# Interleaving the TensorE row transposes and score matmuls of the next tile with the pooling matmuls of the previous tile, with new ScalarE and TensorE schedule points

A Trainium2 kernel in raw Bass, reviewed for correctness before it was run.

## The reference

~~~python
import numpy as np
import jax
import jax.numpy as jnp
def _softmax(x, axis=-1):
    return jax.nn.softmax(x, axis=axis)
def _gelu(x):
    return jax.nn.gelu(x, approximate=True)
def _silu(x):
    return jax.nn.silu(x)
def _sigmoid(x):
    return jax.nn.sigmoid(x)
def _layernorm(x, axis=-1, eps=1e-05):
    m = jnp.mean(x, axis=axis, keepdims=True)
    v = jnp.var(x, axis=axis, keepdims=True)
    return (x - m) / jnp.sqrt(v + eps)
def _scatter_add(tgt, idx, src, axis=0):
    return tgt.at[idx].add(src)
def _segment_sum(src, seg, n):
    return jax.ops.segment_sum(src, seg, n)
kernel_name = 'mk_rec_standalone_d1_rec_r8_a6d737'
def setup_inputs(seed: int=0):
    np.random.seed(seed)
    _w = jnp.asarray
    def _rec_inputs():
        import jax
        import jax.numpy as jnp
        _rk = jax.random.key(seed)
        r_x = -0.000112629 + 1.00026 * jax.random.normal(jax.random.fold_in(_rk, 1), (1024, 50, 300), jnp.float32)
        r_label_embedding = -1.64977e-06 + 0.999867 * jax.random.normal(jax.random.fold_in(_rk, 2), (1024, 200, 300), jnp.float32)
        return (r_x, r_label_embedding)
    r_x, r_label_embedding = _rec_inputs()
    def _L0_rec_setup():
        import jax, jax.numpy as jnp
        import numpy as np
        E, U, C, T, N, B, K = (300, 300, 4, 8, 50, 512, 200)
        P = E * (E - 1) // 2
        PAD = jnp.float32(-2 ** 32 + 1)
        def _attn_pool(x, mask, w_a, b_a, w_b):
            score = jnp.exp((x @ w_a + b_a) @ w_b)
            score = jnp.where(mask == 0, PAD, score)
            p = jax.nn.softmax(score, axis=1)
            return jnp.einsum('bne,bn->be', x, p[..., 0])
        key = jax.random.key(seed)
        ks = jax.random.split(key, 20)
        s = 0.02
        return {'x': jax.random.normal(ks[0], (B, N, E), jnp.float32), 'label_embedding': jax.random.normal(ks[1], (B, K, U), jnp.float32), 'w1': jax.random.normal(ks[2], (E, T), jnp.float32) * s, 'b1': jnp.zeros((T,), jnp.float32), 'w2': jax.random.normal(ks[3], (T, 1), jnp.float32) * s, 'w3': jax.random.normal(ks[4], (E, T), jnp.float32) * s, 'b3': jnp.zeros((T,), jnp.float32), 'w4': jax.random.normal(ks[5], (T, 1), jnp.float32) * s, 'w5': jax.random.normal(ks[6], (2 * E, E), jnp.float32) * s, 'b5': jnp.zeros((E,), jnp.float32), 'w6': jax.random.normal(ks[7], (E, E), jnp.float32) * s, 'b6': jnp.zeros((E,), jnp.float32), 'w7': jax.random.normal(ks[8], (P, E), jnp.float32) * s, 'b7': jnp.zeros((E,), jnp.float32), 'w8': jax.random.normal(ks[9], (2 * E, U), jnp.float32) * s, 'b8': jnp.zeros((U,), jnp.float32), 'v': jax.random.uniform(ks[10], (E, C), jnp.float32)}
    _L0_rec_all = _L0_rec_setup()
    _L0_rec_in = {k: v for k, v in _L0_rec_all.items() if k in ('w1', 'b1', 'w2', 'w3', 'b3', 'w4', 'w5', 'b5', 'w6', 'b6', 'w7', 'b7', 'w8', 'b8', 'v')}
    del _L0_rec_all
    return {'r_x': r_x, 'r_label_embedding': r_label_embedding, 'L0_rec_w1': _L0_rec_in['w1'], 'L0_rec_b1': _L0_rec_in['b1'], 'L0_rec_w2': _L0_rec_in['w2'], 'L0_rec_w3': _L0_rec_in['w3'], 'L0_rec_b3': _L0_rec_in['b3'], 'L0_rec_w4': _L0_rec_in['w4'], 'L0_rec_w5': _L0_rec_in['w5'], 'L0_rec_b5': _L0_rec_in['b5'], 'L0_rec_w6': _L0_rec_in['w6'], 'L0_rec_b6': _L0_rec_in['b6'], 'L0_rec_w7': _L0_rec_in['w7'], 'L0_rec_b7': _L0_rec_in['b7'], 'L0_rec_w8': _L0_rec_in['w8'], 'L0_rec_b8': _L0_rec_in['b8'], 'L0_rec_v': _L0_rec_in['v']}
def reference(r_x, r_label_embedding, L0_rec_w1, L0_rec_b1, L0_rec_w2, L0_rec_w3, L0_rec_b3, L0_rec_w4, L0_rec_w5, L0_rec_b5, L0_rec_w6, L0_rec_b6, L0_rec_w7, L0_rec_b7, L0_rec_w8, L0_rec_b8, L0_rec_v):
    import jax
    import jax.numpy as jnp
    def _L0_rec_ref(x, label_embedding, w1, b1, w2, w3, b3, w4, w5, b5, w6, b6, w7, b7, w8, b8, v):
        import jax, jax.numpy as jnp
        import numpy as np
        E, U, C, T, N, B, K = (300, 300, 4, 8, 50, 512, 200)
        P = E * (E - 1) // 2
        PAD = jnp.float32(-2 ** 32 + 1)
        def _attn_pool(x, mask, w_a, b_a, w_b):
            score = jnp.exp((x @ w_a + b_a) @ w_b)
            score = jnp.where(mask == 0, PAD, score)
            p = jax.nn.softmax(score, axis=1)
            return jnp.einsum('bne,bn->be', x, p[..., 0])
        mask = jnp.sign(jnp.sum(jnp.abs(x), axis=2))[..., None]
        q1 = _attn_pool(x, mask, w1, b1, w2)
        q2 = _attn_pool(x, mask, w3, b3, w4)
        h = jnp.concatenate([q1, q2], axis=1) @ w5 + b5
        f6 = h @ w6 + b6
        iu, ju = jnp.triu_indices(E, k=1)
        g = (v @ v.T)[iu, ju]
        cross = h[:, iu] * h[:, ju] * g
        f7 = cross @ w7 + b7
        out8 = jnp.concatenate([f6, f7], axis=1) @ w8 + b8
        return jnp.einsum('bu,bku->bk', out8, label_embedding)
    y = _L0_rec_ref(r_x, r_label_embedding, L0_rec_w1, L0_rec_b1, L0_rec_w2, L0_rec_w3, L0_rec_b3, L0_rec_w4, L0_rec_w5, L0_rec_b5, L0_rec_w6, L0_rec_b6, L0_rec_w7, L0_rec_b7, L0_rec_w8, L0_rec_b8, L0_rec_v)
    return y
_drawn_inputs = setup_inputs
def setup_inputs(seed=0):
    import zlib
    import numpy as np
    out = dict(_drawn_inputs(seed))
    spreads = {'L0_rec_b1': (0.0, 0.8),
     'L0_rec_b3': (0.0, 0.8),
     'L0_rec_b5': (0.0, 0.1),
     'L0_rec_b6': (0.0, 0.1),
     'L0_rec_b7': (0.0, 0.1),
     'L0_rec_b8': (0.0, 0.1)}
    factors = {'L0_rec_w1': 8.0, 'L0_rec_w2': 8.0, 'L0_rec_w3': 8.0, 'L0_rec_w4': 8.0}
    for name, (base, spread) in spreads.items():
        noise = np.random.default_rng([zlib.crc32(name.encode()), seed]).standard_normal(out[name].shape)
        drawn = base * np.exp(spread * noise) if base else spread * noise
        out[name] = jnp.asarray(drawn.astype(out[name].dtype))
    for name, factor in factors.items():
        out[name] = (out[name] * factor).astype(out[name].dtype)
    return out
~~~

## The kernel before

This version passed the check below.

Parts that the change does not touch are left out, as marked.

~~~python
from contextlib import ExitStack
import concourse.bass as bass
from concourse import mybir
F32 = mybir.dt.float32
U32 = mybir.dt.uint32
BF16 = mybir.dt.bfloat16
F32R = mybir.dt.float32r
ALU = mybir.AluOpType
ACT = mybir.ActivationFunctionType
AX = mybir.AxisListType
P = 128
PAD = float(-2 ** 32 + 1)
def rec_kernel(nc, x, label, w1, b1, w2, w3, b3, w4, w5, b5, w6, b6, w7, b7, w8, b8, v, out):
    B, N, E = x.shape
    K = label.shape[1]
    HID = w1.shape[1]
    VC = v.shape[1]
    PAIRS = E * (E - 1) // 2
    NBT = B // P
    CHUNKS = [(c * P, min(P, E - c * P)) for c in range((E + P - 1) // P)]
    NCH = len(CHUNKS)
    UB = P // 2
    T = N // 2
    NS = B // UB
    XSLOTS = 3
    XPRE, XBODY, XLOOPS = 4, 6, 2
    XPOST = NS - XPRE - XBODY * XLOOPS
    MAX_AT, NORM_AT = 3, 12
    EXP_AT, OUT_AT = 3, 5
    TURN_AT, LATE_AT = 18, 4
    FOLD_AT = 13
    PE_STEPS = (3, 7)
    TPE = 4
    TDV = T - TPE
    TURNED_AT = (6, 8, 10, 12)
    HALVES = ((0, (T + 1) // 2), ((T + 1) // 2, T))
    DG, AG = 4, 1
    DGS, AGS = -(-TDV // DG), -(-T // AG)
    assert TPE % 2 == 0 and AGS % 2 == 1 and XBODY % 6 == 0 and XPRE % 2 == 0
    KB = 13
    BLK = P * KB
    NBLK = (PAIRS + BLK - 1) // BLK
    LASTP = (PAIRS - (NBLK - 1) * BLK) // KB
    assert LASTP * KB == PAIRS - (NBLK - 1) * BLK
    TB = 3
    BODY = 2 * TB
    LOOPS = (NBLK - 1) // BODY
    REST = NBLK - BODY * LOOPS
    assert NBLK % 2 == 1 and NBLK % TB == 0 and REST % 2 == 1
    GROUPS = [(0, 3), (3, 3), (6, 2)]
    NB = max(n for _, n in GROUPS)
    WC = 4
    SPLIT = (3, 2, 1)
    PAIRS_BY = 11
    OUT8_BY = 6
    KNEXT = 10
    LR = 10
    LC = K // LR
    LSLOTS = 5
    assert LC % LSLOTS == 0
    row_start = [i * (E - 1) - i * (i - 1) // 2 for i in range(E)]
    ctx = ExitStack()
    with ctx:
        def sb(name, shape, dt=F32):
            return ctx.enter_context(nc.sbuf_tensor(name, shape, dt))
        def sem(name):
            return ctx.enter_context(nc.semaphore(name))
        stream = sb("stream", [P, 2 * T * E])
        w7ring = sb("w7ring", [P, 2 * KB * E])
        cross = sb("cross", [P, 2 * NB * BLK])
        xslot = [stream[:, 0:T * E], stream[:, T * E:2 * T * E], w7ring[:, 0:T * E]]
        xslot = [a.rearrange("p (t e) -> p t e", e=E) for a in xslot]
        lslot = [stream[:, k * LR * E:(k + 1) * LR * E].rearrange("p (r e) -> p r e", e=E)
                 for k in range(LSLOTS)]
        w7blk = [w7ring[:, k * KB * E:(k + 1) * KB * E] for k in range(2)]
        cblk = [cross[:, k * NB * BLK:(k + 1) * NB * BLK].rearrange("p (b c) -> p b c", c=BLK)
                for k in range(2)]
        at = [0]
        def take(cols, end):
            at[0] += cols
# ... lines 81 to 97 left out
        onehot = take(UB, 2 * NB * BLK)
        rowT = take(2 * NCH * P, 2 * NB * BLK).rearrange("p (k c) -> p k c", k=2)
        ucol = take(2 * NCH, 2 * NB * BLK)
        cT = [sb(f"cT{k}", [P, NB * P]) for k in range(TB)]
        cHL = [sb(f"cHL{k}", [P, 2, NB * P], F32R) for k in range(TB)]
# ... lines 103 to 130 left out
        gflat = nc.dram_tensor("g_flat", [1, PAIRS], F32, kind="Internal").ap()
        dots = [small[:, k, :, 0:TDV] for k in range(XSLOTS)]
        expo = [small[:, k, :, T:2 * T] for k in range(XSLOTS)]
        prob = [small[:, k, :, 2 * T:3 * T] for k in range(XSLOTS)]
# ... lines 135 to 141 left out
        bank = [ctx.enter_context(nc.psum_tensor(f"bank{k}", [P, 512], F32)) for k in range(8)]
        acc = bank[0:NB]
        turned = bank[3:3 + TB]
        side = bank[6:8]
        absolutes = bank[2:4]
        turning = bank[4:6]
        SCORES = 384
        small_in = sem("small_in")
# ... lines 150 to 155 left out
        g_in = sem("g_in")
        x_in = [sem(f"x_in{k}") for k in range(XSLOTS)]
        half_used = sem("half_used")
        dots_done = sem("dots_done")
        abs_done = sem("abs_done")
        row_turned = sem("row_turned")
        rowT_out = sem("rowT_out")
        row_scored = sem("row_scored")
        exp_done = sem("exp_done")
        max_done = sem("max_done")
        prob_raw = sem("prob_raw")
        prob_done = sem("prob_done")
        weights_done = sem("weights_done")
        pool_out = sem("pool_out")
        fold_mm = sem("fold_mm")
        fold_ev = sem("fold_ev")
# ... lines 172 to 191 left out
        STEPS = (1, 2)
        CH_BT = sum(STEPS)
        SMALL_LOADS = 3 * 2 + 2 + 2
        W_LOADS = 5 * 2 + 3 + 2 * NCH
        FOLD = 6 * NCH + 1
        def at_tile(t, m):
            return t[:, m, :] if isinstance(m, int) else t[:, bass.ds(m, 1), :].rearrange("p o e -> p (o e)")
        x_v = x.rearrange("(s b) (f t) e -> s (b f) (t e)", b=UB, f=2)
        label_v = label.rearrange("(m p) (c r) e -> m p c (r e)", p=P, r=LR)
# ... lines 201 to 203 left out
        class Tile:
            def __init__(self, i, k):
# ... lines 206 to 211 left out
                self.second = isinstance(i, int) and k == 1
            def prev(self, d):
                return Tile(self.i, self.k - d)
        def chain_under(tile):
# ... lines 216 to 231 left out
        def _(sp):
# ... lines 233 to 242 left out
            sp.dma_start(w1T[:, 1, E:E + 1], col(b3)).then_inc(small_in, 16)
            sp.dma_start(xslot[0], x_v[0]).then_inc(x_in[0], 16)
            rows_in(w6nat, w6, w_in)
            rows_in(w8a, w8[0:E, :], w_in)
# ... lines 247 to 249 left out
            for k, b in ((B5, b5), (B8, b8), (B7, b7)):
                sp.dma_start(brow[32 * k:32 * k + 1, :], row(b)).then_inc(w_in, 16)
            for k, b in enumerate((b5, b6)):
                for c, (o, n) in enumerate(CHUNKS):
                    sp.dma_start(bcol[0:n, k, c:c + 1], col(b)[o:o + n, :],
                                 allow_slow_non_contiguous=True).then_inc(w_in, 16)
            for n in range(1, XSLOTS):
                sp.dma_start(xslot[n], x_v[n]).then_inc(x_in[n], 16)
            sp.wait_ge(set_ev, 7 + NCH)
            share = -(-(E - 1) // (NS - XSLOTS))
            for n in range(XSLOTS, NS):
                sp.wait_ge(half_used, 2 * (n - XSLOTS + 1))
                sp.dma_start(xslot[n % XSLOTS], x_v[n]).then_inc(x_in[n % XSLOTS], 16)
                for i in range((n - XSLOTS) * share, min((n - XSLOTS + 1) * share, E - 1)):
                    sp.dma_start(gflat[:, row_start[i]:row_start[i + 1]],
# ... lines 265 to 270 left out
            sp.dma_start(gcol[0:LASTP, NBLK - 1, :],
                         gflat[:, full:PAIRS].rearrange("o (p k) -> (o p) k", k=KB)).then_inc(g_in, 16)
            sp.wait_ge(half_used, 2 * NS)
            sp.wait_ge(w7_in[1], 48)
            for c in range(LSLOTS):
# ... lines 276 to 285 left out
        def _(pool):
# ... lines 287 to 299 left out
            for tile in pooling_tiles(pool):
                pool.wait_ge(prob_done, tile.n + 1)
                for h, (t0, t1) in enumerate(HALVES):
                    if not tile.first:
                        pool.wait_ge(half_used, tile.n * 2 + (h - 1))
                    nc.gpsimd.tensor_tensor(
                        weights[h],
                        prob[tile.slot][:, :, t0:t1].rearrange("p h t -> p t h").unsqueeze(3).to_broadcast(
                            [P, t1 - t0, 2, UB]),
                        onehot.unsqueeze(1).unsqueeze(1).to_broadcast([P, t1 - t0, 2, UB]),
# ... lines 310 to 316 left out
        def _(pe):
            pe.wait_ge(consts, 6)
            pe.wait_ge(small_in, 16 * SMALL_LOADS)
            for hd in range(2):
                for c, (o, n) in enumerate(CHUNKS):
                    mm = pe.transpose(bank[2 + hd][0:HID, o:o + n], w1nat[0:n, hd, c, :], ident[0:n, 0:n])
                mm.then_inc(set_mm, 1)
            for c, (o, n) in enumerate(CHUNKS):
                mm = pe.transpose(bank[4][0:VC, o:o + n], vnat[0:n, c, :], ident[0:n, 0:n])
            mm.then_inc(set_mm, 1)
            pe.wait_ge(set_ev, 3)
            pe.wait_ge(vconsts, 3)
            for hd in range(2):
                pe.matmul(bank[6 + hd][:, 0:E + 1], w2bc[:, hd, :], w1T[:, hd, :],
                          start=True, stop=True).then_inc(set_mm, 1)
            for c, (o, n) in enumerate(CHUNKS):
                pe.matmul(bank[2 + c][0:n, 0:E], vT[:, o:o + n], vT, start=True, stop=True).then_inc(set_mm, 1)
            for c, (o, n) in enumerate(CHUNKS):
                for hd in range(2):
                    mm = pe.matmul(bank[5][0:n, 2 * c + hd:2 * c + hd + 1], w1T[:, hd, o:o + n],
                                   w2sb[:, hd:hd + 1], start=True, stop=True)
            mm.then_inc(set_mm, 1)
            def tturn(dst, src):
                for c, (o, n) in enumerate(CHUNKS):
                    mm = pe.transpose(dst[0:n, c * P:(c + 1) * P], src[:, o:o + n], ident[:])
                return mm
# ... lines 343 to 345 left out
            def rows_mm(dst, lhs, rhs, bias, nlhs):
                mm = spread_row(dst, bias)
                for q in range(nlhs):
                    n = CHUNKS[q % NCH][1]
                    mm = pe.matmul(dst[:, 0:E], lhs(q)[0:n, :], rhs[0:n, q, :], start=False, stop=(q == nlhs - 1))
                return mm
            def chain(m, s, step):
                if step == 0:
                    pe.wait_ge(pool_out, m * 2 + s + 1)
                pe.wait_ge(chain_ev, m * CH_BT + s + step)
                dst = side[step % 2]
                if step == 0:
                    mm = tturn(dst, flat[:, s, :])
                else:
                    pools = lambda q: turnT[:, q % NCH, q // NCH, :]
                    rows_mm(dst, pools, w5sb, B5, 2 * NCH)
                    mm = rows_mm(side[0], pools, w568, B_OUT, 2 * NCH)
                mm.then_inc(chain_mm, 1)
            def fold_weights():
                pe.wait_ge(w_in, 16 * W_LOADS)
                fold = bank[4:8]
                steps = iter(range(FOLD))
                def fold_step(made):
                    j = next(steps)
                    if max(made, j - len(fold) + 1) > 0:
                        pe.wait_ge(fold_ev, max(made, j - len(fold) + 1))
                    return fold[j % len(fold)]
                for c, (o, n) in enumerate(CHUNKS):
                    dst = fold_step(0)
                    for q, (oq, nq) in enumerate(CHUNKS):
                        mm = pe.transpose(dst[0:n, oq:oq + nq], w6nat[0:nq, q, o:o + n], ident[0:nq, 0:nq])
                    mm.then_inc(fold_mm, 1)
                for q, (oq, nq) in enumerate(CHUNKS):
                    dst = fold_step(NCH)
                    for c, (o, n) in enumerate(CHUNKS):
                        mm = pe.matmul(dst[0:nq, 0:E], w6T[0:n, c, oq:oq + nq], w8a[0:n, c, :],
                                       start=(c == 0), stop=(c == NCH - 1))
                    mm.then_inc(fold_mm, 1)
                for hd in range(2):
                    for c, (o, n) in enumerate(CHUNKS):
                        dst = fold_step(0)
                        for q, (oq, nq) in enumerate(CHUNKS):
                            mm = pe.transpose(dst[0:n, oq:oq + nq], w5sb[0:nq, hd * NCH + q, o:o + n],
                                              ident[0:nq, 0:nq])
                        mm.then_inc(fold_mm, 1)
                for hd in range(2):
                    for q, (oq, nq) in enumerate(CHUNKS):
                        dst = fold_step(4 * NCH)
                        for c, (o, n) in enumerate(CHUNKS):
                            mm = pe.matmul(dst[0:nq, 0:E], w5T[0:n, hd, c, oq:oq + nq], w68[0:n, c, :],
                                           start=(c == 0), stop=(c == NCH - 1))
                        mm.then_inc(fold_mm, 1)
                dst = fold_step(2 * NCH)
                pe.matmul(dst[0:1, 0:E], ones[32 * B8:32 * B8 + 1, 0:1], brow[32 * B8:32 * B8 + 1, :],
                          start=True, stop=False)
                for k, w in ((0, w68), (1, w8a)):
                    for c, (o, n) in enumerate(CHUNKS):
                        mm = pe.matmul(dst[0:1, 0:E], bcol[0:n, k, c:c + 1], w[0:n, c, :], start=False,
                                       stop=(k == 1 and c == NCH - 1))
                mm.then_inc(fold_mm, 1)
                pe.wait_ge(fold_ev, FOLD)
            def score_rows(tile):
                n = tile.n * TPE
                pe.wait_ge(x_in[tile.slot], tile.landed)
                for r in range(TPE + 1):
                    if r < TPE:
                        if not (tile.first and r < 2):
                            pe.wait_ge(rowT_out, n + (r - 1))
                        mm = tturn(turning[r % 2], xslot[tile.slot][:, TDV + r, :])
                        mm.then_inc(row_turned, 1)
                    if r == 1 and not (tile.first or tile.second):
                        pe.wait_ge(pool_out, tile.n - 1)
                    if r:
                        pe.wait_ge(rowT_out, n + r)
                        o = SCORES + 2 * (r - 1)
                        for c, (_, w) in enumerate(CHUNKS):
                            mm = pe.matmul(bank[tile.half][:, o:o + 2],
                                           rowT[0:w, (r - 1) % 2, c * P:(c + 1) * P],
                                           ucol[0:w, 2 * c:2 * c + 2], start=(c == 0), stop=(c == NCH - 1))
                        mm.then_inc(row_scored, 1)
            def pool_rows(tile):
                steps = chain_under(tile)
                for h, (t0, t1) in enumerate(HALVES):
                    pe.wait_ge(weights_done, tile.n * 2 + (h + 1))
                    for t in range(t0, t1):
                        mm = pe.matmul(bank[tile.half][:, 0:E], weights[h][:, t - t0],
                                       xslot[tile.slot][:, t, :], start=(t == 0), stop=(t == T - 1))
                        if t in PE_STEPS and steps:
                            chain(*steps.pop(0))
                    mm.then_inc(half_used, 1)
                assert not steps
            pe.wait_ge(set_ev, 7 + NCH)
            for tile in pooling_tiles(pe):
                score_rows(tile)
                if tile.first:
                    fold_weights()
                else:
                    pool_rows(tile.prev(1))
            pool_rows(Tile(0, NS - 1))
            for step in range(STEPS[1]):
                chain(NBT - 1, 1, step)
            loads = [0, 0]
            for g, (b0, nb) in enumerate(GROUPS):
                blk0, tile0 = g * NBLK, g * NBLK * KB
                def turn(blk, k):
                    if k == 0:
                        pe.wait_ge(c_ready, blk[0] + (blk0 + blk[1] + 1))
                    q = (tile0 + blk[1] * KB + k) % TB
                    for b in range(nb):
                        mm = pe.transpose(turned[q][:, b * P:(b + 1) * P],
                                          cblk[(blk0 + blk[1]) % 2][:, b, k:BLK:KB], ident[:])
                    mm.then_inc(turned_done, 1)
                def contract(blk, i, k, landed, np_):
                    slot, q = (blk0 + blk) % 2, (tile0 + blk * KB + k) % TB
                    last = blk == NBLK - 1 and k == KB - 1
                    chunk = split_chunk(g, k)
                    if k == 0:
                        pe.wait_ge(w7_in[slot], landed)
                    if chunk is not None and k % WC == 0:
                        pe.wait_ge(wL_done, i * (BODY * SPLIT[g]) + (chunks0[g] + blk * SPLIT[g] + chunk + 1))
                    pe.wait_ge(cT_done, i * (BODY * KB) + (tile0 + blk * KB + k + 1))
                    if chunk is None:
                        passes = [(cT[q], w7blk[slot][:, k * E:(k + 1) * E])]
                    else:
                        wb, r = wHL[(chunks0[g] + blk * SPLIT[g] + chunk) % 2], k % WC
                        wh, wl = wb[:, 0, r * E:(r + 1) * E], wb[:, 1, r * E:(r + 1) * E]
                        passes = [(cHL[q][:, 0], wh), (cHL[q][:, 0], wl), (cHL[q][:, 1], wh)]
                    for j, (lhs, rhs) in enumerate(passes):
                        if j == 2:
                            pe.wait_ge(cL_done, i * (BODY * WC * SPLIT[g])
                                       + (WC * (chunks0[g] + blk * SPLIT[g]) + k + 1))
                        for b in range(nb):
                            mm = pe.matmul(acc[b][:, 0:E], lhs[0:np_, b * P:(b + 1) * P], rhs[0:np_, :],
                                           start=False, stop=last and j == len(passes) - 1)
                            if k == KB - 3 and j == 0 and b == 0:
                                mm.then_inc(c_used, 1)
                    if last:
                        mm.then_inc(acc_done, 1)
                    elif k == KB - 1:
                        mm.then_inc(w7_used, 1)
                    elif chunk is not None and k % WC == WC - 1:
                        mm.then_inc(split_used, 1)
                if g == 0:
                    pe.wait_ge(chain_ev, CH_BT * NBT)
                else:
                    pe.wait_ge(f7_out, b0)
                for b in range(nb):
# ... lines 493 to 499 left out
                s0, s1 = blk0 % 2, (blk0 + 1) % 2
                def tile_step(i, blk, k, landed, np_):
                    ahead = blk * KB + k + 2
                    if not isinstance(i, int) or ahead < NBLK * KB:
                        turn((i * BODY, ahead // KB), ahead % KB)
                    contract(blk, i, k, landed, np_)
                with pe.Fori(0, LOOPS) as i:
                    for blk in range(BODY):
                        for k in range(KB):
                            tile_step(i, blk, k, (i * (BODY // 2) + (loads[(s0, s1)[blk % 2]] + blk // 2 + 1)) * 16, P)
                for blk in range(NBLK - REST, NBLK):
                    slot = (s0, s1)[blk % 2]
                    for k in range(KB):
                        if blk < NBLK - 1:
                            tile_step(0, blk, k, 16 * (loads[slot] + blk // 2 + 1), P)
                        else:
                            tile_step(0, blk, k, 16 * (loads[slot] + blk // 2 + 2), LASTP)
                loads[s0] += NBLK // 2 + 2
                loads[s1] += NBLK // 2
                for b in range(nb):
                    e = 2 * (b0 + b)
                    pe.wait_ge(f7_out, b0 + b + 1)
                    if e:
                        pe.wait_ge(end_ev, e)
                    tturn(side[0], flat[:, b, :]).then_inc(end_mm, 1)
                    pe.wait_ge(end_ev, e + 1)
                    pe.matmul(side[1][:, 0:E], ident[:], out8[:, b0 + b, :], start=True, stop=False)
                    for c, (_, n) in enumerate(CHUNKS):
                        mm = pe.matmul(side[1][:, 0:E], turn1[0:n, c, :], w8b[0:n, c, :],
                                       start=False, stop=(c == NCH - 1))
                    mm.then_inc(end_mm, 1)
        @block.scalar
        def _(act):
            def cp(dst, src):
                return nc.scalar.activation(dst, src, ACT.Copy)
            def absolute(tile, t):
                grp, r = t // AG, t % AG
                if r == 0 and not (tile.first and grp < 2):
                    act.wait_ge(abs_done, tile.n * AGS + (grp - 1))
                ins = nc.scalar.activation(absolutes[(tile.half + grp) % 2 * AG + r][:, 0:E],
                                           xslot[tile.slot][:, t, :], ACT.Abs,
                                           accum_out=absum[:, tile.slot, t:t + 1])
                if r == AG - 1 or t == T - 1:
                    ins.then_inc(abs_done, 1)
            def turned_row(tile, r):
                n = tile.n * TPE
                act.wait_ge(row_turned, n + (r + 1))
                if not (tile.first and r < 2):
                    act.wait_ge(row_scored, n + (r - 1))
                full, w = (NCH - 1) * P, CHUNKS[-1][1]
                cp(rowT[:, r % 2, 0:full], turning[r % 2][:, 0:full])
                cp(rowT[0:w, r % 2, full:], turning[r % 2][0:w, full:NCH * P]).then_inc(rowT_out, 1)
            def exps(tile):
                act.wait_ge(row_scored, (tile.n + 1) * TPE)
                of_pe = bank[tile.half][:, SCORES:SCORES + 2 * TPE].rearrange("p (t h) -> p h t", h=2)
                for hd in range(2):
                    nc.scalar.activation(expo[tile.slot][:, hd, TDV:T], of_pe[:, hd], ACT.Exp,
                                         bias=ubc[:, hd, E:E + 1])
                act.wait_ge(dots_done, (tile.n + 1) * (2 * DGS))
                for hd in range(2):
                    ins = nc.scalar.activation(expo[tile.slot][:, hd, 0:TDV], dots[tile.slot][:, hd, :], ACT.Exp,
                                               bias=ubc[:, hd, E:E + 1])
                ins.then_inc(exp_done, 1)
            def softexp(tile):
                k = tile.slot
                act.wait_ge(max_done, tile.n + 1)
                for hd in range(2):
# ... lines 567 to 569 left out
            def turned_out(dst3, src):
                cp(dst3[:, 0:NCH - 1], src[:, 0:(NCH - 1) * P].rearrange("p (c b) -> p c b", b=P))
                n = CHUNKS[-1][1]
                return cp(dst3[0:n, NCH - 1], src[0:n, (NCH - 1) * P:NCH * P])
            def pools_turned(src, s):
                for c, (_, n) in enumerate(CHUNKS):
                    ins = cp(turnT[0:n, c, :, s * UB:(s + 1) * UB],
                             src[0:n, c * P:(c + 1) * P].rearrange("p (h b) -> p h b", h=2))
                return ins
            def chain_out(m, s, step):
                act.wait_ge(chain_mm, m * CH_BT + (s + step + 1))
                src = side[step % 2]
                if step == 0:
                    ins = pools_turned(src, s)
                else:
                    cp(at_tile(h_all, m), src[:, 0:E])
                    ins = cp(at_tile(out8, m), side[0][:, 0:E])
                ins.then_inc(chain_ev, 1)
            def pools_out(m, s):
                act.wait_ge(half_used, m * 4 + (2 * s + 2))
                cp(flat[:, s, :], bank[s][:, 0:E]).then_inc(pool_out, 1)
            def fold_outs():
                fold = bank[4:8]
                places = [w6T[0:n, c, :] for c, (_, n) in enumerate(CHUNKS)]
                places += [w68[0:n, c, :] for c, (_, n) in enumerate(CHUNKS)]
                places += [w5T[0:n, hd, c, :] for hd in range(2) for c, (_, n) in enumerate(CHUNKS)]
                places += [w568[0:n, hd * NCH + c, :] for hd in range(2) for c, (_, n) in enumerate(CHUNKS)]
                places += [brow[32 * B_OUT:32 * B_OUT + 1, :]]
                for j, place in enumerate(places):
                    act.wait_ge(fold_mm, j + 1)
                    cp(place, fold[j % len(fold)][0:place.shape[0], 0:E]).then_inc(fold_ev, 1)
                    yield
            full = (NBLK - 1) * BLK
            w7_v = w7[0:full, :].rearrange("(n p k) e -> n p (k e)", p=P, k=KB)
            w7_last = w7[full:PAIRS, :].rearrange("(p k) e -> p (k e)", k=KB)
            def load(slot, blk):
                act.dma_start(w7blk[slot], w7_v[blk] if isinstance(blk, int) else
                              w7_v[bass.ds(blk, 1)].rearrange("o p c -> (o p) c")).then_inc(w7_in[slot], 16)
            def load_last(slot):
                cut = LASTP // 16 * 16
                act.dma_start(w7blk[slot][0:cut], w7_last[0:cut]).then_inc(w7_in[slot], 16)
                act.dma_start(w7blk[slot][cut:LASTP], w7_last[cut:LASTP]).then_inc(w7_in[slot], 16)
            act.wait_ge(set_ev, 7 + NCH)
            fold_out = fold_outs()
            for tile in pooling_tiles(act):
                before = [] if tile.first else [tile.prev(1)]
                chains = chain_under(before[0]) if before else []
                late = chain_under(tile.prev(2))[1:] if before and not before[0].first else []
                if before:
                    exps(before[0])
                act.wait_ge(x_in[tile.slot], tile.landed)
                for t in range(T):
                    absolute(tile, t)
                    if tile.first and t >= FOLD_AT:
                        next(fold_out)
                    if tile.second and t == EXP_AT + 1:
                        for _ in fold_out:
                            pass
                    if t == EXP_AT and before:
                        softexp(before[0])
                    if t == LATE_AT and late:
                        chain_out(*late[0])
                    if t in TURNED_AT:
                        turned_row(tile, TURNED_AT.index(t))
                    if t == OUT_AT and before and not before[0].first:
                        pools_out(tile.prev(2).m, tile.half)
                    if t == TURN_AT and chains:
                        chain_out(*chains[0])
            exps(Tile(0, NS - 1))
            softexp(Tile(0, NS - 1))
            chain_out(NBT - 2, 1, 1)
            pools_out(NBT - 1, 0)
            load(0, 0)
            for step in chain_under(Tile(0, NS - 1)):
                chain_out(*step)
            pools_out(NBT - 1, 1)
            for step in range(STEPS[1]):
                chain_out(NBT - 1, 1, step)
            act.wait_ge(g_in, 32)
            loads = [0, 0]
            for g, (b0, nb) in enumerate(GROUPS):
                blk0, tile0, used = g * NBLK, g * NBLK * KB, g * (NBLK - 1)
                s0, s1 = blk0 % 2, (blk0 + 1) % 2
                def scaled(tiles, blk, k, gblk, np_):
                    act.wait_ge(turned_done, tiles + (tile0 + blk * KB + k + 1))
                    q = (tile0 + blk * KB + k) % TB
                    dst = cT[q] if split_chunk(g, k) is None else cHL[q][:, 0]
                    nc.scalar.activation(dst[0:np_, 0:nb * P], turned[q][0:np_, 0:nb * P], ACT.Copy,
                                         scale=gblk[0:np_, k:k + 1]).then_inc(cT_done, 1)
                def w7_high(i, blk, chunk, landed, np_=P):
                    c = chunks0[g] + blk * SPLIT[g] + chunk
                    if chunk == 0:
                        act.wait_ge(w7_in[(blk0 + blk) % 2], landed)
                    if c > 0:
                        act.wait_ge(split_used, i * (BODY * SPLIT[g]) + c)
                    nc.scalar.activation(wHL[c % 2][0:np_, 0, :],
                                         w7blk[(blk0 + blk) % 2][0:np_, chunk * WC * E:(chunk + 1) * WC * E],
                                         ACT.Copy).then_inc(wH_done, 1)
                def w7_highs(i, blk, k, landed, np_=P, np_next=P):
                    if k % WC == 1 and k // WC + 1 < SPLIT[g]:
                        w7_high(i, blk, k // WC + 1, None, np_)
                    if k == KNEXT and landed is not None:
                        w7_high(i, blk + 1, 0, landed, np_next)
                l0, l1 = 16 * loads[s0], 16 * loads[s1]
                w7_high(0, 0, 0, l0 + 16)
                with act.Fori(0, LOOPS) as i:
                    for blk in range(BODY):
                        for k in range(KB):
                            scaled(i * (BODY * KB), blk, k, at_tile(gcol, i * BODY + blk), P)
# ... lines 679 to 683 left out
                for blk in range(NBLK - REST, NBLK):
                    for k in range(KB):
                        scaled(0, blk, k, gcol[:, blk, :], P if blk < NBLK - 1 else LASTP)
                        nxt = blk + 1
                        landed = (l0, l1)[nxt % 2] + 16 * (nxt // 2 + (1 if nxt < NBLK - 1 else 2))
                        w7_highs(0, blk, k, landed if nxt < NBLK else None,
                                 P if blk < NBLK - 1 else LASTP, P if blk < NBLK - 2 else LASTP)
                        if k == 2:
                            act.wait_ge(w7_used, used + blk + 1)
# ... lines 693 to 710 left out
        def _(dve):
# ... lines 712 to 715 left out
            for hd in range(2):
                dve.wait_ge(set_mm, hd + 1)
                nc.vector.tensor_copy(w1T[:, hd, 0:E], bank[2 + hd][0:HID, 0:E]).then_inc(set_ev, 1)
            dve.wait_ge(set_mm, 3)
            nc.vector.tensor_copy(vT, bank[4][0:VC, 0:E]).then_inc(set_ev, 1)
            for hd in range(2):
                dve.wait_ge(set_mm, 4 + hd)
                nc.vector.tensor_copy(ubc[:, hd, :], bank[6 + hd][:, 0:E + 1]).then_inc(set_ev, 1)
            for c, (o, n) in enumerate(CHUNKS):
                dve.wait_ge(set_mm, 6 + c)
                nc.vector.tensor_copy(gram[0:n, c, :], bank[2 + c][0:n, 0:E]).then_inc(set_ev, 1)
            dve.wait_ge(set_mm, 6 + NCH)
            full, n = 2 * (NCH - 1), CHUNKS[-1][1]
            nc.vector.tensor_copy(ucol[:, 0:full], bank[5][:, 0:full]).then_inc(set_ev, 1)
            nc.vector.tensor_copy(ucol[0:n, full:], bank[5][0:n, full:2 * NCH]).then_inc(set_ev, 1)
            dve.wait_ge(set_ev, 7 + NCH)
            SWAP = [q ^ 1 for q in range(32)]
            def score_row(tile, q):
                hd, t = q // TDV, q % TDV
                grp, r = hd * DGS + t // DG, t % DG
                if r == 0 and not (tile.first and grp < 2):
                    dve.wait_ge(dots_done, tile.n * (2 * DGS) + (grp - 1))
                ins = nc.vector.scalar_tensor_tensor(
                    out=products[:, grp % 2, r, :], in0=xslot[tile.slot][:, t, :], scalar=1.0,
                    in1=ubc[:, hd, 0:E], op0=ALU.mult, op1=ALU.mult,
                    accum_out=dots[tile.slot][:, hd, t:t + 1])
                if r == DG - 1 or t == TDV - 1:
                    ins.then_inc(dots_done, 1)
            LINKS = 8
# ... lines 745 to 749 left out
            def maxima(n, k):
                dve.wait_ge(exp_done, n + 1)
                dve.wait_ge(abs_done, (n + 1) * AGS)
                linked(nc.vector.tensor_scalar(masked[:, k, :], absum[:, k, :], 0.0, None, ALU.is_equal), n, 1)
                carry()
                for hd in range(2):
# ... lines 756 to 761 left out
                linked(nc.vector.tensor_tensor(maxi[k], maxi[k], maxo[k], ALU.max), n, 5)
                nc.vector.tensor_scalar(nmax[k], maxi[k], -1.0, None, ALU.mult).then_inc(max_done, 1)
            def normalise(n, k):
                dve.wait_ge(prob_raw, n + 1)
# ... lines 766 to 771 left out
            for tile in pooling_tiles(dve):
                dve.wait_ge(x_in[tile.slot], tile.landed)
                for q in range(2 * TDV):
                    score_row(tile, q)
                    if not tile.first and q == MAX_AT:
                        maxima(tile.prev(1).n, tile.prev(1).slot)
                    if not tile.first and q == NORM_AT:
                        normalise(tile.prev(1).n, tile.prev(1).slot)
            maxima(NS - 1, (NS - 1) % XSLOTS)
            normalise(NS - 1, (NS - 1) % XSLOTS)
            def label_row(m, j, q):
                c, r = q // LR, q % LR
# ... lines 784 to 828 left out
            dve.wait_ge(g_stored, 16 * (E - 1))
            dve.wait_ge(half_used, 2 * NS - 1)
            for r in range(len(rows_of(0))):
                pair_row(0, 0, r)
# ... lines 833 to 890 left out
_ORDER = ["r_x", "r_label_embedding"] + ["L0_rec_" + n for n in
          ("w1", "b1", "w2", "w3", "b3", "w4", "w5", "b5", "w6", "b6", "w7", "b7", "w8", "b8", "v")]
def kernel(**inputs):
# ... lines 894 to 898 left out
    for name in _ORDER:
        a = np.ascontiguousarray(inputs[name])
        arrays[f"in_{name}"] = a
        args.append(nc.dram_tensor(f"in_{name}", a.shape, mybir.dt.from_np(a.dtype), kind="ExternalInput").ap())
    users, labels = inputs["r_label_embedding"].shape[:2]
    args.append(nc.dram_tensor("scores", (users, labels), F32, kind="ExternalOutput").ap())
# ... lines 905 to 908 left out
~~~

## The change

TensorE used to turn and score the four rows of a tile in one block, stalling on ScalarE's copies, before it pooled the previous tile. The change splits that block into `turn_row` and `score_row` and places them between the 25 pooling matmuls, so the round trip through ScalarE hides under pooling work. ScalarE's copies of the turned rows move later in its tile, the first tile gets its own earlier points, and the second chain step moves to the end of pooling. The arithmetic is meant to stay the same.

~~~diff
--- before.py
+++ after.py
@@ -26,14 +26,16 @@
     XPRE, XBODY, XLOOPS = 4, 6, 2
     XPOST = NS - XPRE - XBODY * XLOOPS
     MAX_AT, NORM_AT = 3, 12
     EXP_AT, OUT_AT = 3, 5
-    TURN_AT, LATE_AT = 18, 4
+    TURN_AT, LATE_AT = 15, 4
+    TURNED0_AT = (5, 7, 9, 11)
     FOLD_AT = 13
-    PE_STEPS = (3, 7)
+    PE_STEPS = (3, 24)
     TPE = 4
     TDV = T - TPE
-    TURNED_AT = (6, 8, 10, 12)
+    ROW_AT, SCORE_AT = (1, 5, 9, 13), (4, 8, 12, 16)
+    TURNED_AT = (14, 17, 19, 21)
     HALVES = ((0, (T + 1) // 2), ((T + 1) // 2, T))
     DG, AG = 4, 1
     DGS, AGS = -(-TDV // DG), -(-T // AG)
     assert TPE % 2 == 0 and AGS % 2 == 1 and XBODY % 6 == 0 and XPRE % 2 == 0
@@ -403,46 +405,53 @@
                         mm = pe.matmul(dst[0:1, 0:E], bcol[0:n, k, c:c + 1], w[0:n, c, :], start=False,
                                        stop=(k == 1 and c == NCH - 1))
                 mm.then_inc(fold_mm, 1)
                 pe.wait_ge(fold_ev, FOLD)
-            def score_rows(tile):
-                n = tile.n * TPE
-                pe.wait_ge(x_in[tile.slot], tile.landed)
-                for r in range(TPE + 1):
-                    if r < TPE:
-                        if not (tile.first and r < 2):
-                            pe.wait_ge(rowT_out, n + (r - 1))
-                        mm = tturn(turning[r % 2], xslot[tile.slot][:, TDV + r, :])
-                        mm.then_inc(row_turned, 1)
-                    if r == 1 and not (tile.first or tile.second):
-                        pe.wait_ge(pool_out, tile.n - 1)
-                    if r:
-                        pe.wait_ge(rowT_out, n + r)
-                        o = SCORES + 2 * (r - 1)
-                        for c, (_, w) in enumerate(CHUNKS):
-                            mm = pe.matmul(bank[tile.half][:, o:o + 2],
-                                           rowT[0:w, (r - 1) % 2, c * P:(c + 1) * P],
-                                           ucol[0:w, 2 * c:2 * c + 2], start=(c == 0), stop=(c == NCH - 1))
-                        mm.then_inc(row_scored, 1)
-            def pool_rows(tile):
+            def turn_row(tile, r):
+                if r == 0:
+                    pe.wait_ge(x_in[tile.slot], tile.landed)
+                if not (tile.first and r < 2):
+                    pe.wait_ge(rowT_out, tile.n * TPE + (r - 1))
+                tturn(turning[r % 2], xslot[tile.slot][:, TDV + r, :]).then_inc(row_turned, 1)
+            def score_row(tile, r):
+                pe.wait_ge(rowT_out, tile.n * TPE + (r + 1))
+                if r == 0 and not (tile.first or tile.second):
+                    pe.wait_ge(pool_out, tile.n - 1)
+                o = SCORES + 2 * r
+                for c, (_, w) in enumerate(CHUNKS):
+                    mm = pe.matmul(bank[tile.half][:, o:o + 2], rowT[0:w, r % 2, c * P:(c + 1) * P],
+                                   ucol[0:w, 2 * c:2 * c + 2], start=(c == 0), stop=(c == NCH - 1))
+                mm.then_inc(row_scored, 1)
+            def pool_rows(tile, scored):
                 steps = chain_under(tile)
                 for h, (t0, t1) in enumerate(HALVES):
                     pe.wait_ge(weights_done, tile.n * 2 + (h + 1))
                     for t in range(t0, t1):
                         mm = pe.matmul(bank[tile.half][:, 0:E], weights[h][:, t - t0],
                                        xslot[tile.slot][:, t, :], start=(t == 0), stop=(t == T - 1))
+                        if t == T - 1:
+                            mm.then_inc(half_used, 1)
+                        if scored and t in SCORE_AT:
+                            score_row(scored, SCORE_AT.index(t))
+                        if scored and t in ROW_AT:
+                            turn_row(scored, ROW_AT.index(t))
                         if t in PE_STEPS and steps:
                             chain(*steps.pop(0))
-                    mm.then_inc(half_used, 1)
+                    if h == 0:
+                        mm.then_inc(half_used, 1)
                 assert not steps
             pe.wait_ge(set_ev, 7 + NCH)
             for tile in pooling_tiles(pe):
-                score_rows(tile)
                 if tile.first:
+                    turn_row(tile, 0)
+                    for r in range(1, TPE):
+                        turn_row(tile, r)
+                        score_row(tile, r - 1)
+                    score_row(tile, TPE - 1)
                     fold_weights()
                 else:
-                    pool_rows(tile.prev(1))
-            pool_rows(Tile(0, NS - 1))
+                    pool_rows(tile.prev(1), tile)
+            pool_rows(Tile(0, NS - 1), None)
             for step in range(STEPS[1]):
                 chain(NBT - 1, 1, step)
             loads = [0, 0]
             for g, (b0, nb) in enumerate(GROUPS):
@@ -628,10 +637,10 @@
                     if t == EXP_AT and before:
                         softexp(before[0])
                     if t == LATE_AT and late:
                         chain_out(*late[0])
-                    if t in TURNED_AT:
-                        turned_row(tile, TURNED_AT.index(t))
+                    if t in (TURNED0_AT if tile.first else TURNED_AT):
+                        turned_row(tile, (TURNED0_AT if tile.first else TURNED_AT).index(t))
                     if t == OUT_AT and before and not before[0].first:
                         pools_out(tile.prev(2).m, tile.half)
                     if t == TURN_AT and chains:
                         chain_out(*chains[0])
~~~

## The check

The check is the build for the chip, then a run in the instruction-level simulator with its race detector on. The run must end, and the outputs must be finite and agree with the reference within bounds. The ways it can end:

A. it passes
B. a data race: two accesses to the same memory (SBUF, PSUM or DRAM) that nothing orders, a PSUM bank conflict among them
C. a semaphore race: a wait that different increments can meet, or an increment or clear that is not ordered with a wait and can change what the wait sees
D. deadlock or hang: instructions wait on each other for ever, whether the build finds the cycle, the simulator stops, or the run times out
E. NaN or inf turns up in an output or on the way
F. wrong values: finite, but they differ from the reference by more than the check allows
G. a read of memory that was never written or still holds another tile's data, or an access out of bounds
H. the build refuses the kernel: no space, an operand or instruction that the hardware rules do not allow, or a check of the builder such as low-precision accumulation
I. the chip stops the program with an error

## The review, before the run

Numbers: T=25, NS=16, TPE=4, HALVES (0,13) and (13,25). While TensorE pools tile n-1, it turns and scores tile n.

**Circular waits, the main risk.** TensorE in trip n:
- t=1: turn 0.
- t=3: chain step 0, which needs `pool_out` ≥ n-1.
- t=4: score 0, which needs `rowT_out` ≥ 4n+1.
- t=5, 8, 9, 12, 13, 16: turn 1, score 1, turn 2, score 2, turn 3, score 3.
- t=24: chain step 1.

ScalarE in trip n:
- t=3: `softexp`.
- t=4: late `chain_out`.
- t=5: `pools_out`.
- t=14, 17, 19, 21: turned rows.
- t=15: `chain_out`.

Merged, ScalarE 3 leads through VectorE and GpSimd to `weights_done` and TensorE 0–1. ScalarE 4 and 5 release TensorE 3. TensorE 1 releases ScalarE 14, which releases TensorE 4. TensorE 3 releases ScalarE 15, and TensorE 5 releases ScalarE 17. The alternation continues to ScalarE 21 and TensorE 16. ScalarE 15 raises `chain_ev` to 3m+2 for TensorE 24, whose `chain_mm` is wanted only at ScalarE t=4 of trip n+1. Every edge points forward.

`exps(n)` at the head of ScalarE's trip n+1 needs `row_scored` ≥ 4n+4. That is TensorE t=16 of trip n, released by ScalarE 21 of trip n.

**First tiles.** `TURNED0_AT` ends at t=11, before `FOLD_AT` = 13, so the four scores of tile 0 can precede `fold_weights`. The unrolled order (turn 0, turn 1, score 0, …, score 3) equals the old loop. Twelve of the 19 fold copies run in tile 0 and seven at t=4 of tile 1, before tile 1's first turned row at t=14. The fold reuses banks 4–7 only after `rowT_out` ≥ 4, so ScalarE has finished with `turning`.

**PSUM.** Pooling of n-1 accumulates in bank[half(n-1)] while scores of n go to the other of banks 0 and 1. Turns use banks 4–5 and chains banks 6–7. The Trainium skill's PSUM page says a starting matmul clears written-bits over its own bank and quadrants, so the open pooling group keeps its bits. `pe.wait_ge(pool_out, tile.n - 1)` still precedes score 0, so ScalarE's read of tile n-2's pool is over. `exps(n-1)` reads its scores before `weights_done` lets pooling write that bank.

**Double buffers.** `turning[r % 2]` is rewritten after `rowT_out` ≥ 4n+r-1, which covers row r-2. `rowT[r % 2]` is rewritten after `row_scored` ≥ 4n+r-1. Both match the old waits.

**Chain step at t=24.** It rewrites `side[0]` after `chain_ev` ≥ 3m+2. The next step 0 waits for `chain_ev` ≥ 3(m+1), which is the late `chain_out`. `turnT` is overwritten only after a later `chain_mm`. `PE_STEPS` = (3, 24) drains at most two steps, so `assert not steps` holds.

**Counts.** `half_used` gets one increment at t=12 and one at t=24, still two per tile and 32 in all. `row_turned`, `rowT_out` and `row_scored` get four per tile.

**x slots.** `turn_row(n, 0)` waits for `x_in`, and pooling of n comes later on the same engine. The reload waits for pooling of that tile, after its turns.

**Tail.** `pool_rows(Tile(0, NS - 1), None)` has one chain step and no scoring. All `rowT` reads precede `half_used` = 31, on which VectorE starts overwriting the `cross` space. That tail step still waits for `chain_ev` ≥ 21, so tiles m=0..6 of `h_all` stay ordered before VectorE's reads.

**Numerics.** The operands are the same, and accumulation order within each group is unchanged.

**Least trust.** `if h == 0: mm.then_inc(half_used, 1)` is reached after `score_row` has been emitted at t=12. The local `mm` is still pooling matmul 12, since `score_row` has its own. The increment therefore lands on the right instruction, provided the builder accepts a late attachment.

Chances: A 89%, B 3%, C 1%, D 3%, E 0.5%, F 1%, G 1%, H 1%, I 0.5%.

Forecast: A.

## The result

The version passed the check.

## Which parts matter

Each of these was run through the same check:

- the change without its part at lines 433 to 435 (from `if t in PE_STEPS and steps:`) of the kernel before: deadlocked ("DeadlockException: Deadlock detected! / simulate(): machine quiescent with 21 timeline(s) still parked — deadlock: /   core 0 I-10866: parked on SemWait { wait: SyncWait { sync_type: semaphore, id: 117, ant_name: Some("exp_done"), wait_mode: sem_ge_imm, wait_value: Some(2), wait_reg: None }, receive_overhead_ns: 11 }")

## Why

In the code, the interleaved calls are the only source of turned and scored rows for every tile after the first, and the one run with a part left out deadlocked without them. Lines 433 to 435 span the chain test and the old `mm.then_inc(half_used, 1)`. The diff there adds the `turn_row` and `score_row` calls and re-places the increment. The message fits the loss of those calls:

- In code order, ScalarE finishes tile 0, runs `exps` of tile 0 at the head of tile 1 (`exp_done` = 1), and reaches `turned_row` of tile 1 at t=14. That waits for `row_turned` ≥ 5.
- Only TensorE's `turn_row` of tile 1 could raise it, and that call is gone, so the count stays at 4.
- `exps` of tile 1 stands behind this wait, at the head of ScalarE's tile 2. VectorE's `maxima` of tile 1, inside its tile 2, needs `exp_done` ≥ 2, the wait in the message.

The other 20 parked timelines are not shown, so ScalarE's place is worked out from the code.

**The TensorE and ScalarE alternation.** While TensorE pools tile n-1, it turns row r at t = 1, 5, 9, 13 and scores it at t = 4, 8, 12, 16. ScalarE copies the rows at t = 14, 17, 19, 21. Each score waits for `rowT_out` ≥ 4n+r+1 and each copy for `row_turned` ≥ 4n+r+1, both raised by positions of the other engine that come earlier in the merged order.

Chain step 1, at TensorE t=24, needs the `chain_out` at ScalarE t=15 (`TURN_AT`), whose own wait is met by chain step 0 at t=3. A slip would be step 1 at t=7 with `TURN_AT` = 20. TensorE would stand before the turn of row 2 at t=9, while ScalarE stood at t=19 waiting for that turn, ahead of its t=20 (not run).

**The first tile.** `fold_weights` follows all four scores on TensorE, and ScalarE's first fold copy is at `FOLD_AT` = 13. `TURNED0_AT` ends at 11, so the rows come out first. With `TURNED_AT` in tile 0, ScalarE would wait at t=13 for `fold_mm` ≥ 1. TensorE would stand before the fold, waiting for `rowT_out` ≥ 1, which ScalarE gives only at t=14. That is a cycle (not run).

**PSUM.** Scores of tile n go to `bank[tile.half]`, while the open pooling group of tile n-1 is in the other of banks 0 and 1. `pe.wait_ge(pool_out, tile.n - 1)` puts score 0 after ScalarE's copy of tile n-2's pool from that bank. By the Trainium skill's "PSUM — Partial Sum Buffer", a starting matmul clears the written-bits of its whole bank in its quadrants. On a chip, scores in the pooling bank would make the next pooling matmul overwrite its sum (not run).

**Two-deep buffers.** `turning[r % 2]` and `rowT[r % 2]` are rewritten only after `rowT_out` and `row_scored` reach 4n+r-1, which covers row r-2. These are the old waits.

**Counts.** `half_used` gets one increment on matmul 12 and one on matmul 24, so two per tile and 32 in all. `score_row` has its own local `mm`, so the increment after the first half still lands on pooling matmul 12.

The evidence does not settle how much slack each position has: no constant was moved alone, and no timing is shown.

## On a chip

No chip run or timing is shown, so whether hiding the row turns under pooling saves time is open. By the Trainium skill's "PSUM — Partial Sum Buffer", two engines on one bank and quadrant at once raise an error; during pooling, banks 0 and 1 are kept safe from this by the `half_used`, `pool_out`, `row_scored` and `weights_done` waits in the code.

## The review in hindsight

The forecast was right. The deciding step was the merged order of the two engines' positions ("Every edge points forward"), together with the first-tile check that `TURNED0_AT` ends before `FOLD_AT`. Both places were worked out with numbers, and both are where a cycle could have formed.

The list of edges has a small gap. It takes `weights_done` to "TensorE 0–1" but does not follow the second wait on it, which `pool_rows` places between t=12 and t=13, ahead of the turn of row 3. That wait depends on GpSimd, which needs `prob_done` for the tile and `half_used` from the previous pooling. Neither depends on the row being turned, so the conclusion stands.

The place named least trustworthy, the late `then_inc` on `mm`, was sound, and the review itself explained why the name still points at the pooling matmul. The left-out run does not test that attachment by itself.

## What to carry to other kernels

When a block of work on one engine is spread between other instructions, list the schedule positions of both engines and check that every wait is met by an instruction the other engine can reach without passing a wait of its own that depends, directly or through a third engine, on the waiting instruction or a later one of the same engine. Check the first trip separately, since setup work may sit behind the same waits. Confirm that the spread calls cover every later trip: in the run without them, the wait reported was on a semaphore downstream of the missing work, which by the code stopped at the second tile.
